# A change to a kernel

A Trainium2 kernel in Tile for eight cores. Each change is traced through the code before it is run; then its result is given, and at the end why.

## The inputs

From the reference program:

~~~python
kernel_name = 'mk_sandwich_d1_jaxref_r4_050e3d'
_drawn_inputs = setup_float32
def setup_float32(seed: int=0):
    np.random.seed(seed)
    _w = jnp.asarray
    def _L0_attn_setup():
        import jax, jax.numpy as jnp
        import numpy as np
        H = 1024
        D = H // 4
        key = jax.random.key(0)
        k1, k2, k3, k4, k5 = jax.random.split(key, 5)
        x = jax.random.normal(k1, (4, 1024, H), dtype=jnp.float32)
        s_in = 1.0 / np.sqrt(H)
        Wqkv = jax.random.normal(k2, (H, 3 * D), dtype=jnp.float32) * s_in
        bqkv = jax.random.normal(k3, (3 * D,), dtype=jnp.float32) * 0.01
        Wo = jax.random.normal(k4, (D, H), dtype=jnp.float32) * (1.0 / np.sqrt(D))
        bo = jax.random.normal(k5, (H,), dtype=jnp.float32) * 0.01
        return {'x': x, 'Wqkv': Wqkv, 'bqkv': bqkv, 'Wo': Wo, 'bo': bo}
    _L0_attn_in = _L0_attn_setup()
    def _L0_ffn_setup():
        import jax, jax.numpy as jnp
        import numpy as np
        D = 1024
        F = 2752
        B, S = (4, 512)
        key = jax.random.key(0)
        k_x, k_g, k_u, k_d = jax.random.split(key, 4)
        scale = 0.02
        return {'x': jax.random.normal(k_x, (B, S, D), dtype=jnp.float32), 'W_gate': jax.random.normal(k_g, (F, D), dtype=jnp.float32) * scale, 'W_up': jax.random.normal(k_u, (F, D), dtype=jnp.float32) * scale, 'W_down': jax.random.normal(k_d, (D, F), dtype=jnp.float32) * scale}
    _L0_ffn_in = _L0_ffn_setup()
    _d = {'L0_attn_x': _L0_attn_in['x'], 'L0_attn_Wqkv': _L0_attn_in['Wqkv'], 'L0_attn_bqkv': _L0_attn_in['bqkv'], 'L0_attn_Wo': _L0_attn_in['Wo'], 'L0_attn_bo': _L0_attn_in['bo'], 'L0_ffn_W_gate': _L0_ffn_in['W_gate'], 'L0_ffn_W_up': _L0_ffn_in['W_up'], 'L0_ffn_W_down': _L0_ffn_in['W_down']}
    _x0 = _d['L0_attn_x']
    _d['L0_attn_x'] = jax.random.normal(jax.random.fold_in(jax.random.key(0), 1), (1, 2048, 1024), dtype=_x0.dtype)
    del _x0
    return _d
def setup_float32(seed=0):
    import zlib
    import numpy as np
    out = dict(_drawn_inputs(seed))
    spreads = {}
    factors = {}
    for name, (base, spread) in spreads.items():
        noise = np.random.default_rng([zlib.crc32(name.encode()), seed]).standard_normal(out[name].shape)
        drawn = base * np.exp(spread * noise) if base else spread * noise
        out[name] = jnp.asarray(drawn.astype(out[name].dtype))
    for name, factor in factors.items():
        out[name] = (out[name] * factor).astype(out[name].dtype)
    return out
def setup_inputs():
    return {k: jnp.asarray(v).astype(jnp.bfloat16) for k, v in setup_float32(0).items()}
~~~

## The kernel

This version passes the check below.

~~~python
import contextlib
from concourse import mybir
from concourse.libnrt import get_dma_mask_from_physical, logical_to_physical_core_id
from concourse.libnrt import PhysicalAddress
from concourse.masks import make_identity
BF = mybir.dt.bfloat16
F32 = mybir.dt.float32
ACT = mybir.ActivationFunctionType
ALU = mybir.AluOpType
AX = mybir.AxisListType
CORES = ("core_a", "core_b", "hbm")
GROUP = [list(range(8))]
P = 128
NT = 22
C1 = 10
D1 = 11
EPS = 1e-5
OUT_ENGINES = 8
def input_shard_spec():
    return {
        "L0_attn_x": (None, CORES, None),
        "L0_ffn_W_gate": (None, CORES),
        "L0_ffn_W_up": (None, CORES),
        "L0_ffn_W_down": (CORES, None),
    }
def route_to_first(arm):
    first = arm.logical - arm.logical % 8
    dst = logical_to_physical_core_id(first, arm.node_id_4 & 1, trn_type="TRN2")
    mask = get_dma_mask_from_physical(arm.pa.phys, dst)
    taken = [e for e in range(16) if mask >> e & 1][-OUT_ENGINES:]
    assert len(taken) == OUT_ENGINES
    pa = PhysicalAddress.from_phys(dst, node_id=arm.node_id_4)
    return pa, sum(1 << e for e in taken)
def kernel(tc, ins, outs):
    nc = tc.nc
    out = outs[0]
    x_in = ins["L0_attn_x"]
    wqkv_in, bqkv_in = ins["L0_attn_Wqkv"], ins["L0_attn_bqkv"]
    wo_in, bo_in = ins["L0_attn_Wo"], ins["L0_attn_bo"]
    wg_in, wu_in, wd_in = ins["L0_ffn_W_gate"], ins["L0_ffn_W_up"], ins["L0_ffn_W_down"]
    ET = mybir.EngineType
    def after(inst, earlier, why):
        tc.add_manual_dep(inst.ins, earlier.ins.name,
                          mybir.DependencyInfo(mybir.DependencyClass.Sync, mybir.DependencyReason.DATA), reason=why)
    es = contextlib.ExitStack()
    with es:
        keep = es.enter_context(tc.sbuf_pool(name="keep", bufs=1))
        natp = es.enter_context(tc.sbuf_pool(name="natp", bufs=1))
        ps_s = es.enter_context(tc.psum_pool(name="ps_s", bufs=4))
        ps_t = es.enter_context(tc.psum_pool(name="ps_t", bufs=2))
        ps_a = es.enter_context(tc.psum_pool(name="ps_a", bufs=2))
        ev_g = keep.tile([P, 8, 2752], BF, name="ev_g")
        ev_u = keep.tile([P, 8, 2752], BF, name="ev_u")
        ev_d = keep.tile([P, 8, NT, P], BF, name="ev_d")
        ev_k = keep.tile([P, 8, 2, 256], BF, name="ev_k")
        ev_v = keep.tile([P, 8, 2, 256], BF, name="ev_v")
        wt1 = keep.tile([P, 2, D1 * P], BF, name="wt1")
        wt2 = keep.tile([P, 2, 1472], BF, name="wt2")
        nat2 = keep.tile([P, NT * P], BF, name="nat2")
        wo = keep.tile([P, 2, 1024], BF, name="wo")
        xb = keep.tile([P, 2, 1024], BF, name="xb")
        qt = keep.tile([P, 2, 256], BF, name="qt")
        vst = keep.tile([P, 2, 256], BF, name="vst")
        bo2 = keep.tile([2, 1024], BF, name="bo2")
        bv = keep.tile([P, 256], BF, name="bv")
        bqk_b = keep.tile([P, 4], BF, name="bqk_b")
        bqk = keep.tile([P, 4], F32, name="bqk")
        ident = keep.tile([P, P], BF, name="ident")
        mhalf = keep.tile([P, 1], F32, name="mhalf")
        stats = keep.tile([P, 2, 12], F32, name="stats")
        mv = keep.tile([P, 2, 3, 2], F32, name="mv")
        rs = keep.tile([P, 2, 3, 1], F32, name="rs")
        mx = keep.tile([P, 2, 7], F32, name="mx")
        sm = keep.tile([P, 2, 8], F32, name="sm")
        hl = keep.tile([P, 2, 2], BF, name="hl")
        nat0 = natp.tile([P, NT * P], BF, tag="n0", name="nat0")
        nat1 = natp.tile([P, NT * P], BF, tag="n1", name="nat1")
        xn = wt2[:, :, 0:1024]
        es.enter_context(tc.manual_schedule(engines={ET.PE, ET.Activation, ET.DVE, ET.Pool, ET.SP}))
        def flat(ap):
            return ap.rearrange("p a b -> p (a b)")
        def load_nat(dst, src, c):
            j0, j1 = (0, C1) if c == 0 else (C1, 21)
            done = nc.sync.dma_start(out=dst[:, j0 * P:j1 * P].rearrange("p (j d) -> p j d", j=j1 - j0),
                                     in_=src[0:2688, :].rearrange("(p j) d -> p j d", j=21)[:, j0:j1, :])
            if c == 1:
                nc.sync.dma_start(out=dst[0:64, 2688:2816], in_=src[2688:2752, :])
            return done
        def ln_finish(t, i, extra=None):
            if extra is None:
                nc.vector.tensor_scalar_add(stats[:, t, 2:3], stats[:, t, 2:3], 1024.0 * EPS)
            else:
                nc.vector.tensor_tensor(out=stats[:, t, 2:3], in0=stats[:, t, 2:3], in1=extra, op=ALU.add)
            nc.vector.bn_aggr(mv[:, t, i, :], stats[:, t, :])
            nc.gpsimd.tensor_tensor(out=rs[:, t, i, :], in0=mv[:, t, i, 1:2], in1=mhalf[:], op=ALU.pow)
        def ln_half(t, h, src):
            nc.vector.bn_stats(stats[:, t, 6 * h:6 * h + 6], src)
        def transpose8(dst, src_blocks, copies, pool=ps_t, tag="pt"):
            n = len(src_blocks) // len(copies)
            pt = pool.tile([P, 8, P], BF, tag=tag, name="pt")
            for j, s in enumerate(src_blocks):
                nc.tensor.transpose(pt[:, j, :], s, ident[:])
            for i, copy in enumerate(copies):
                copy(dst[:, i * n:(i + 1) * n, :], pt[:, i * n:(i + 1) * n, :])
        coll = tc.collective(
            replica_groups=GROUP, shared_outs=[ev_k[:], ev_v[:], ev_g[:], ev_u[:], ev_d[:]], sems=8)
        def bcast(i, dst, src):
            inc = cc.remote_dma_broadcast_einops(dst, src, remote_sem=cc.sems[i], repeat="R p f -> S p R f")
            cc.wait_inc(cc.sems[i], inc, acquire=[dst])
        with tc.sbuf_pool(name="early", bufs=1) as ep:
            wqkv = ep.tile([P, 8, 768], BF, name="wqkv")
            xnT = ep.tile([P, 8, 256], BF, name="xnT")
            kst = ep.tile([P, 2, 256], BF, name="kst")
            wq_src = wqkv_in.rearrange("(k p) f -> p k f", p=P)
            def load_w(c):
                nc.sync.dma_start(out=wqkv[:, :, c * 256:(c + 1) * 256], in_=wq_src[:, :, c * 256:(c + 1) * 256])
            for t in range(2):
                for eng, hs in ((nc.sync, slice(0, 512)), (nc.scalar, slice(512, 1024))):
                    eng.dma_start(out=xb[:, t, hs], in_=x_in[0, t * P:(t + 1) * P, hs])
            load_w(1)
            load_nat(nat0, wg_in, 0)
            load_w(0)
            load_w(2)
            load_nat(nat1, wu_in, 0)
            load_nat(nat0, wg_in, 1)
            wo_load = nc.sync.dma_start(out=wo[:], in_=wo_in.rearrange("(k p) c -> p k c", p=P))
            u2_load = load_nat(nat1, wu_in, 1)
            d_load = nc.sync.dma_start(out=nat2[:, 0:2752], in_=wd_in[:, :])
            nc.scalar.dma_start(out=bqk_b[:], in_=bqkv_in[0:512].rearrange("(k p) -> p k", p=P))
            nc.scalar.dma_start(out=bv[:], in_=bqkv_in[512:768].unsqueeze(0).broadcast_to([P, 256]))
            nc.scalar.dma_start(out=bo2[:], in_=bo_in[:].unsqueeze(0).broadcast_to([2, 1024]))
            nc.vector.memset(kst[:], 0.0)
            warm = ps_s.tile([P, 512], F32, tag="s", name="warm")
            def warm_up(n):
                for i in range(n):
                    nc.tensor.matmul(warm[:], lhsT=kst[:, 0, 0:P], rhs=flat(kst[:]), start=True, stop=True)
            warm_up(15)
            make_identity(nc, ident[:])
            nc.gpsimd.memset(mhalf[:], -0.5)
            cc = coll.__enter__()
            ln_half(0, 0, xb[:, 0, 0:512])
            ln_half(0, 1, xb[:, 0, 512:1024])
            ln_half(1, 0, xb[:, 1, 0:512])
            ln_finish(0, 0)
            ln_half(1, 1, xb[:, 1, 512:1024])
            ln_finish(1, 0)
            nc.gpsimd.tensor_copy(bqk[:], bqk_b[:])
            for t in range(2):
                nc.vector.tensor_scalar(out=xn[:, t, :], in0=xb[:, t, :], scalar1=mv[:, t, 0, 0:1],
                                        scalar2=rs[:, t, 0, :], op0=ALU.subtract, op1=ALU.mult)
            for t in range(2):
                transpose8(xnT[:, :, t * P:(t + 1) * P], [xn[:, t, k * P:(k + 1) * P] for k in range(8)],
                           [nc.vector.tensor_copy])
            def gu_part(slot, natt, c, copy, pool=ps_t, tag="pt"):
                lo, hi = (0, C1) if c == 0 else (C1, NT)
                for j0 in range(lo, hi, 8):
                    j1 = min(j0 + 8, hi)
                    pt = pool.tile([P, 8, P], BF, tag=tag, name="pt")
                    for j in range(j0, j1):
                        if j < 21:
                            nc.tensor.transpose(pt[:, j - j0, :], natt[:, j * P:(j + 1) * P], ident[:])
                        else:
                            nc.tensor.transpose(pt[:, j - j0, 0:64], natt[0:64, j * P:(j + 1) * P], ident[0:64, 0:64])
                    n = min(j1 * P, 2752) - j0 * P
                    done = copy(slot[:, (j0 - lo) * P:(j0 - lo) * P + n], flat(pt[:])[:, 0:n])
                return done
            def gu_send(slot, sem, ev, c):
                lo, hi = (0, C1) if c == 0 else (C1, NT)
                w = min(hi * P, 2752) - lo * P
                bcast(sem, ev[:, :, lo * P:lo * P + w], slot[:, 0:w])
            gu_part(wt1[:, 0, :], nat0, 0, nc.scalar.copy, ps_a, "acc")
            def proj_T(dst, col0, bias0, pool, tag):
                for dh in range(2):
                    ps = pool.tile([P, 256], F32, tag=tag, name="ps")
                    for k in range(8):
                        nc.tensor.matmul(ps[:], lhsT=wqkv[:, k, col0 + dh * P:col0 + (dh + 1) * P],
                                         rhs=xnT[:, k, :], start=(k == 0), stop=(k == 7))
                    last = nc.scalar.activation(dst[:, dh, :], ps[:], ACT.Identity,
                                                bias=bqk[:, bias0 + dh:bias0 + dh + 1])
                return last
            kdone = proj_T(kst, 256, 2, ps_s, "s")
            after(wo_load, kdone, "K first")
            bcast(0, ev_k[:].rearrange("p r a b -> p r (a b)"), flat(kst[:]))
            proj_T(qt, 0, 0, ps_s, "s")
            for t in range(2):
                vps = ps_a.tile([P, 256], F32, tag="acc", name="vps")
                for k in range(8):
                    nc.tensor.matmul(vps[:], lhsT=xnT[:, k, t * P:(t + 1) * P],
                                     rhs=wqkv[:, k, 512:768], start=(k == 0), stop=(k == 7))
                nc.vector.tensor_tensor(out=vst[:, t, :], in0=vps[:], in1=bv[:], op=ALU.add)
            bcast(1, ev_v[:].rearrange("p r a b -> p r (a b)"), flat(vst[:]))
            gu_send(wt1[:, 0, :], 2, ev_g, 0)
        lp = es.enter_context(tc.sbuf_pool(name="late", bufs=1, reuse_waits="tile"))
        prT = lp.tile([P, 16, P], BF, tag="prT", name="prT")
        oT = lp.tile([P, 2, P], BF, name="oT")
        denT = lp.tile([2, P], BF, name="denT")
        att = [None, None]
        x2 = [None, None]
        def one_bank():
            return ps_s.tile([P, 512], F32, tag="s", name="s")
        def scores(t, i):
            s = one_bank()
            for dh in range(2):
                nc.tensor.matmul(s[:], lhsT=qt[:, dh, t * P:(t + 1) * P], rhs=ev_k[:, 2 * i:2 * i + 2, dh, :],
                                 start=(dh == 0), stop=(dh == 1))
            return s
        def row_max(t, i, s):
            nc.vector.reduce_max(mx[:, t, i:i + 1], s[:], axis=AX.X)
            if i == 1:
                nc.vector.tensor_scalar(out=mx[:, t, 4:5], in0=mx[:, t, 0:1], scalar1=mx[:, t, 1:2],
                                        scalar2=-1.0 / 16.0, op0=ALU.max, op1=ALU.mult)
            elif i > 1:
                nc.vector.scalar_tensor_tensor(out=mx[:, t, 8 - i:9 - i], in0=mx[:, t, i:i + 1], scalar=-1.0 / 16.0,
                                               in1=mx[:, t, 4:5] if i == 2 else mx[:, t, 6:7],
                                               op0=ALU.mult, op1=ALU.min)
        def exps(t, c, s):
            pr = lp.tile([P, 1024], BF, tag="pr", bufs=2, name="pr")
            for b in range(2):
                i = 2 * c + b
                nc.scalar.activation(pr[:, b * 512:(b + 1) * 512], s[i][:], ACT.Exp, bias=mx[:, t, 4 + c:5 + c],
                                     scale=1.0 / 16.0, accum_out=sm[:, t, i:i + 1])
            return pr
        def rescale(t, pr):
            nc.vector.tensor_scalar_mul(pr[:], pr[:], sm[:, t, 4:5])
        def factor(t):
            nc.scalar.activation(sm[:, t, 4:5], mx[:, t, 4:5], ACT.Exp, bias=mx[:, t, 5:6], scale=-1.0)
        def filler(n, pool=ps_t, tag="pt"):
            pt = pool.tile([P, 512], F32, tag=tag, name="filler")
            for i in range(n):
                nc.tensor.matmul(pt[:], lhsT=qt[:, 0, 0:P], rhs=flat(qt[:]), start=True, stop=True)
        def prob_T(g, pr, copies, pool=ps_t, tag="pt"):
            transpose8(prT[:, 8 * g:8 * g + 8, :], [pr[:, j * P:(j + 1) * P] for j in range(8)], copies, pool, tag)
        def denominators(t):
            den, part = sm[:, t, 5:6], sm[:, t, 7:8]
            nc.vector.tensor_tensor(out=part, in0=sm[:, t, 2:3], in1=sm[:, t, 3:4], op=ALU.add)
            nc.vector.tensor_tensor(out=den, in0=sm[:, t, 0:1], in1=sm[:, t, 1:2], op=ALU.add)
            yield
            nc.vector.scalar_tensor_tensor(out=den, in0=den, scalar=sm[:, t, 4:5], in1=part,
                                           op0=ALU.mult, op1=ALU.add)
            yield
            nc.vector.tensor_copy(hl[:, t, 0:1], den)
            nc.vector.scalar_tensor_tensor(out=sm[:, t, 6:7], in0=den, scalar=1024.0 * EPS, in1=den,
                                           op0=ALU.mult, op1=ALU.mult)
            yield
            nc.vector.tensor_tensor(out=hl[:, t, 1:2], in0=den, in1=hl[:, t, 0:1], op=ALU.subtract)
            yield
        def den_row(t, copy, pool=ps_t, tag="pt"):
            dps = pool.tile([P, P], F32, tag=tag, name="dps")
            nc.tensor.matmul(dps[0:2, :], lhsT=hl[:, t, :], rhs=ident[:], start=True, stop=True)
            copy(denT[:], dps[0:2, :])
        def values(ops, copies):
            for dh in range(2):
                for kb in range(16):
                    nc.tensor.matmul(ops[dh], lhsT=ev_v[:, kb // 2, kb % 2, dh * P:(dh + 1) * P],
                                     rhs=prT[:, kb, :], start=(kb == 0), stop=(kb == 15))
            for dh in range(2):
                copies[dh](oT[:, dh, :], ops[dh])
        def project(z):
            for h in range(2):
                nc.tensor.matmul(z[h], lhsT=denT[:], rhs=bo2[:, h * 512:(h + 1) * 512], start=True, stop=False)
            for h in range(2):
                hs = slice(h * 512, (h + 1) * 512)
                for dh in range(2):
                    nc.tensor.matmul(z[h], lhsT=oT[:, dh, :], rhs=wo[:, dh, hs], start=False, stop=(dh == 1))
            return z
        def norm_steps(t, z):
            for h in range(2):
                ln_half(t, h, z[h])
            ln_finish(t, 1, extra=sm[:, t, 6:7])
            yield "normed"
            x2[t] = lp.tile([P, 1024], F32, name=f"x2_{t}")
            for h in range(2):
                hs = slice(h * 512, (h + 1) * 512)
                nc.vector.scalar_tensor_tensor(out=x2[t][:, hs], in0=z[h], scalar=rs[:, t, 1, :],
                                               in1=xb[:, t, hs], op0=ALU.mult, op1=ALU.add)
                yield "residual"
                ln_half(t, h, x2[t][:, hs])
                yield "moments"
            ln_finish(t, 2)
            yield "scaled"
            xn2 = lp.tile([P, 1024], BF, tag="pr", bufs=2, name="xn2")
            nc.vector.tensor_scalar(out=xn2[:], in0=x2[t][:], scalar1=mv[:, t, 2, 0:1],
                                    scalar2=rs[:, t, 2, :], op0=ALU.subtract, op1=ALU.mult)
            yield "applied"
            if t == 0:
                att[0] = lp.tile([P, 8, P], BF, name="xn2T0")
            else:
                att[1] = n1b[:, D1 * P:D1 * P + 1024].rearrange("p (k r) -> p k r", k=8)
            transpose8(att[t][:, :, :], [xn2[:, k * P:(k + 1) * P] for k in range(8)],
                       [nc.vector.tensor_copy, nc.scalar.copy])
            nc.vector.tensor_scalar(out=mx[:, t, 0:1], in0=mv[:, t, 1, 0:1], scalar1=rs[:, t, 1, :],
                                    scalar2=-1.0, op0=ALU.mult, op1=ALU.mult)
            nc.scalar.activation(x2[t][:], x2[t][:], ACT.Identity, bias=mx[:, t, 0:1])
            yield
        sA, prA, sB, prB = [], [], [], []
        for i in range(4):
            sA.append(scores(0, i))
            row_max(0, i, sA[i])
            if i == 3:
                factor(0)
            if i % 2:
                prA.append(exps(0, i // 2, sA))
        u1 = gu_part(wt1[:, 1, :], nat1, 0, nc.scalar.copy, ps_a, "acc")
        gu_send(wt1[:, 1, :], 3, ev_u, 0)
        after(u2_load, u1, "K, V first")
        filler(3)
        for i in range(2):
            sB.append(scores(1, i))
        rescale(0, prA[0])
        for g in range(2):
            prob_T(g, prA[g], [nc.vector.tensor_copy])
        for i in range(2, 4):
            sB.append(scores(1, i))
        den0, den1 = denominators(0), denominators(1)
        next(den0)
        row_max(1, 0, sB[0])
        next(den0)
        row_max(1, 1, sB[1])
        next(den0)
        next(den0)
        row_max(1, 2, sB[2])
        values([ps_a.tile([P, P], F32, tag="acc", name="ops")[:] for _ in range(2)],
               [nc.scalar.copy, nc.vector.tensor_copy])
        den_row(0, nc.vector.tensor_copy)
        prB.append(exps(1, 0, sB))
        row_max(1, 3, sB[3])
        factor(1)
        prB.append(exps(1, 1, sB))
        zA = project([ps_t.tile([P, 512], F32, tag="pt", name="z")[:] for _ in range(2)])
        chain0 = norm_steps(0, zA)
        next(chain0)
        rescale(1, prB[0])
        for g in range(2):
            prob_T(g, prB[g], [nc.scalar.copy], ps_a, "acc")
        for _ in den1:
            next(chain0)
        filler(2, ps_a, "acc")
        opsB = [one_bank()[:, 0:P] for _ in range(2)]
        values(opsB, [nc.scalar.copy, nc.scalar.copy])
        den_row(1, nc.scalar.copy, ps_a, "acc")
        zB = project([one_bank()[:] for _ in range(2)])
        chain1 = norm_steps(1, zB)
        for _ in chain0:
            pass
        gu_part(wt2[:, 0, :], nat0, 1, nc.scalar.copy)
        gu_send(wt2[:, 0, :], 4, ev_g, 1)
        ht = natp.tile([P, NT * P], BF, tag="n0", name="ht")
        n1b = natp.tile([P, NT * P], BF, tag="n1", name="n1b")
        def hid(t, j):
            return n1b[:, j * P:(j + 1) * P] if t == 1 and j < C1 else ht[:, j * P:(j + 1) * P]
        def gate_up(t, jp):
            gu = ps_a.tile([P, 4, P], F32, tag="acc", name="gu")
            for q, ev in ((0, ev_g), (2, ev_u)):
                for jj in range(2):
                    j = jp + jj
                    f0 = min(j * P, 2752 - P)
                    for k in range(8):
                        nc.tensor.matmul(gu[:, q + jj, :], lhsT=ev[:, k, f0:f0 + P],
                                         rhs=att[t][:, k, :], start=(k == 0), stop=(k == 7))
            th = lp.tile([P, 2, P], F32, tag="th", bufs=2, name="th")
            src = n1b if t == 1 and jp < C1 else ht
            dst = src[:, jp * P:(jp + 2) * P].rearrange("p (a b) -> p a b", b=P)
            nc.scalar.activation(th[:], gu[:, 0:2, :], ACT.Tanh, scale=0.5)
            nc.vector.scalar_tensor_tensor(out=th[:], in0=th[:], scalar=1.0, in1=gu[:, 0:2, :],
                                           op0=ALU.add, op1=ALU.mult)
            nc.vector.tensor_tensor(out=dst, in0=th[:], in1=gu[:, 2:4, :], op=ALU.mult)
        def d_part(c):
            lo, hi = (0, D1) if c == 0 else (D1, NT)
            if c == 1:
                nc.vector.memset(wt1[0:64, c, 10 * P:11 * P], 0.0)
            for j0 in range(lo, hi, 8):
                j1 = min(j0 + 8, hi)
                pt = ps_t.tile([P, 8, P], BF, tag="pt", name="pt")
                for j in range(j0, j1):
                    if j < 21:
                        src = nat2[:, 0:2688].rearrange("d (p j) -> d j p", j=21)[:, j, :]
                        nc.tensor.transpose(pt[:, j - j0, :], src, ident[:])
                    else:
                        nc.tensor.transpose(pt[:, j - j0, :], nat2[:, 2624:2752], ident[:])
                full = min(j1, 21) - j0
                nc.scalar.mul(wt1[:, c, (j0 - lo) * P:(j0 - lo + full) * P], flat(pt[:, 0:full, :]), 0.5)
                if j1 == NT:
                    nc.scalar.mul(wt1[64:P, c, 10 * P:11 * P], pt[64:P, full, :], 0.5)
            bcast(6 + c, ev_d[:, :, lo:hi, :].rearrange("p r t d -> p r (t d)"), wt1[:, c, :])
        def down(t):
            y = []
            for h in range(2):
                y.append(ps_s.tile([P, 512], F32, tag="s", name="y"))
                for j in range(NT):
                    nc.tensor.matmul(y[h][:], lhsT=hid(t, j),
                                     rhs=ev_d[:, 4 * h:4 * h + 4, j, :], start=(j == 0), stop=(j == NT - 1))
                ln_half(t, h, y[h][:])
            return y
        def finish_steps(t, y):
            ln_finish(t, 0)
            zy = lp.tile([P, 1024], F32, tag="prT", name="zy")
            nc.vector.tensor_scalar_mul(mx[:, t, 1:2], mv[:, t, 0, 0:1], -1.0)
            nc.vector.tensor_scalar(out=zy[:, 0:512], in0=y[0][:], scalar1=mv[:, t, 0, 0:1], scalar2=None,
                                    op0=ALU.subtract)
            nc.scalar.activation(zy[:, 512:1024], y[1][:], ACT.Identity, bias=mx[:, t, 1:2])
            yield
            yo = lp.tile([P, 1024], BF, tag="pr", bufs=2, name="yo")
            orow = out[0].rearrange("(r t p) d -> t p r d", r=8, t=2)[t]
            quarters = [slice(q * 256, (q + 1) * 256) for q in range(4)]
            for qs in quarters:
                nc.vector.scalar_tensor_tensor(out=yo[:, qs], in0=zy[:, qs], scalar=rs[:, t, 0, :],
                                               in1=x2[t][:, qs], op0=ALU.mult, op1=ALU.add)
            lands = [ev_k[:, :, 0, :], ev_k[:, :, 1, :], ev_v[:, :, 0, :], ev_v[:, :, 1, :]]
            with tc.collective(replica_groups=GROUP, shared_outs=[ev_k[:], ev_v[:]], sems=4,
                               alternate_barrier_sems=True) as co:
                for arm in tc.SwitchCoreId([ET.Pool], n=256):
                    pa, mask = route_to_first(arm)
                    rank = arm.logical % 8
                    for q, qs in enumerate(quarters):
                        co.remote_dma(lands[q][:, rank], yo[:, qs], remote_sem=co.sems[q],
                                      pid=pa.pnc, routing_id=pa.rid, dma_engine_mask=mask)
                    if rank == 0:
                        for q in range(4):
                            co.wait_inc(co.sems[q], 8 * OUT_ENGINES, acquire=[lands[q]])
            for q, qs in enumerate(quarters):
                nc.sync.dma_start(out=orow[:, :, qs], in_=lands[q])
            yield
        for jp in range(0, C1, 2):
            next(chain1, None)
            gate_up(0, jp)
            if jp == 6:
                gu_part(wt2[:, 1, :], nat1, 1, nc.scalar.copy)
                gu_send(wt2[:, 1, :], 5, ev_u, 1)
        for _ in chain1:
            pass
        for jp in range(0, C1, 2):
            gate_up(1, jp)
            if jp == 2:
                d_part(0)
            if jp == 6:
                d_part(1)
                coll.__exit__(None, None, None)
        for jp in range(C1, NT, 2):
            gate_up(0, jp)
        fin0 = finish_steps(0, down(0))
        for jp in range(C1, NT, 2):
            next(fin0, None)
            gate_up(1, jp)
        for _ in finish_steps(1, down(1)):
            pass
~~~

## The check

Each version is built for the chip and then run in the instruction-level simulator with its race detector on. The run must end, and the outputs must be finite and agree with the reference within bounds. A version can fail by a data race, a semaphore race, a deadlock, NaN or inf, wrong values, a read of memory that it has not written, or a refusal by the build. The simulator fills memory that was never written with NaN and refuses most reads of bytes that still belong to an earlier tile. Tile gives a tile its slot at its first write; tiles of one tag take their slots in the order in which the code first writes them, while other ready work may be reordered; a deadlock over slots is found when the kernel is built. The race detector takes semaphore waits and drains, with what follows from them, as order. Queue order serves between TensorE's matmuls and transposes, except in the row-tile case below; on another engine it does not order a compute instruction's write after an earlier compute instruction's read, whatever the distance. It also counts as data races, when nothing orders them, two engines on one PSUM bank and 32-partition quadrant, reads included; two matmuls from different row tiles of one tiling mode into one bank and quadrant; and two Pool instructions in which different Q7 cores both read or both write the same 16 partitions, the cores being counted from each operand's start partition. A wait on an engine's compute instruction covers its earlier compute instructions. Most reads of SBUF or PSUM bytes last written under another tensor's name are refused, padding included.

## Change 1, to the kernel above

~~~diff
--- before.py
+++ after.py
@@ -12,7 +12,7 @@
 GROUP = [list(range(8))]
 P = 128
 NT = 22
-C1 = 10
+CH = [0, 8, 14, 22]
 D1 = 11
 EPS = 1e-5
 OUT_ENGINES = 8
@@ -55,7 +55,7 @@
         ev_k = keep.tile([P, 8, 2, 256], BF, name="ev_k")
         ev_v = keep.tile([P, 8, 2, 256], BF, name="ev_v")
         wt1 = keep.tile([P, 2, D1 * P], BF, name="wt1")
-        wt2 = keep.tile([P, 2, 1472], BF, name="wt2")
+        wt2 = keep.tile([P, 2, D1 * P], BF, name="wt2")
         nat2 = keep.tile([P, NT * P], BF, name="nat2")
         wo = keep.tile([P, 2, 1024], BF, name="wo")
         xb = keep.tile([P, 2, 1024], BF, name="xb")
@@ -73,6 +73,7 @@
         mx = keep.tile([P, 2, 7], F32, name="mx")
         sm = keep.tile([P, 2, 8], F32, name="sm")
         hl = keep.tile([P, 2, 2], BF, name="hl")
+        cv = keep.tile([P, 2, 4], F32, name="cv")
         nat0 = natp.tile([P, NT * P], BF, tag="n0", name="nat0")
         nat1 = natp.tile([P, NT * P], BF, tag="n1", name="nat1")
         xn = wt2[:, :, 0:1024]
@@ -80,21 +81,23 @@
         def flat(ap):
             return ap.rearrange("p a b -> p (a b)")
         def load_nat(dst, src, c):
-            j0, j1 = (0, C1) if c == 0 else (C1, 21)
+            j0, j1 = CH[c], min(CH[c + 1], 21)
             done = nc.sync.dma_start(out=dst[:, j0 * P:j1 * P].rearrange("p (j d) -> p j d", j=j1 - j0),
                                      in_=src[0:2688, :].rearrange("(p j) d -> p j d", j=21)[:, j0:j1, :])
-            if c == 1:
+            if c == 2:
                 nc.sync.dma_start(out=dst[0:64, 2688:2816], in_=src[2688:2752, :])
             return done
-        def ln_finish(t, i, extra=None):
-            if extra is None:
+        def ln_half(t, h, src, eps=None):
+            nc.vector.bn_stats(stats[:, t, 6 * h:6 * h + 6], src)
+            if h == 0 and eps is None:
                 nc.vector.tensor_scalar_add(stats[:, t, 2:3], stats[:, t, 2:3], 1024.0 * EPS)
-            else:
-                nc.vector.tensor_tensor(out=stats[:, t, 2:3], in0=stats[:, t, 2:3], in1=extra, op=ALU.add)
+            elif h == 0:
+                nc.vector.tensor_tensor(out=stats[:, t, 2:3], in0=stats[:, t, 2:3], in1=eps, op=ALU.add)
+        def inv_sqrt(dst, src):
+            nc.gpsimd.tensor_tensor(out=dst, in0=src, in1=mhalf[:], op=ALU.pow)
+        def ln_finish(t, i):
             nc.vector.bn_aggr(mv[:, t, i, :], stats[:, t, :])
-            nc.gpsimd.tensor_tensor(out=rs[:, t, i, :], in0=mv[:, t, i, 1:2], in1=mhalf[:], op=ALU.pow)
-        def ln_half(t, h, src):
-            nc.vector.bn_stats(stats[:, t, 6 * h:6 * h + 6], src)
+            inv_sqrt(rs[:, t, i, :], mv[:, t, i, 1:2])
         def transpose8(dst, src_blocks, copies, pool=ps_t, tag="pt"):
             n = len(src_blocks) // len(copies)
             pt = pool.tile([P, 8, P], BF, tag=tag, name="pt")
@@ -103,7 +106,7 @@
             for i, copy in enumerate(copies):
                 copy(dst[:, i * n:(i + 1) * n, :], pt[:, i * n:(i + 1) * n, :])
         coll = tc.collective(
-            replica_groups=GROUP, shared_outs=[ev_k[:], ev_v[:], ev_g[:], ev_u[:], ev_d[:]], sems=8)
+            replica_groups=GROUP, shared_outs=[ev_k[:], ev_v[:], ev_g[:], ev_u[:], ev_d[:]], sems=10)
         def bcast(i, dst, src):
             inc = cc.remote_dma_broadcast_einops(dst, src, remote_sem=cc.sems[i], repeat="R p f -> S p R f")
             cc.wait_inc(cc.sems[i], inc, acquire=[dst])
@@ -123,8 +126,10 @@
             load_w(2)
             load_nat(nat1, wu_in, 0)
             load_nat(nat0, wg_in, 1)
+            load_nat(nat1, wu_in, 1)
             wo_load = nc.sync.dma_start(out=wo[:], in_=wo_in.rearrange("(k p) c -> p k c", p=P))
-            u2_load = load_nat(nat1, wu_in, 1)
+            late_load = load_nat(nat0, wg_in, 2)
+            load_nat(nat1, wu_in, 2)
             d_load = nc.sync.dma_start(out=nat2[:, 0:2752], in_=wd_in[:, :])
             nc.scalar.dma_start(out=bqk_b[:], in_=bqkv_in[0:512].rearrange("(k p) -> p k", p=P))
             nc.scalar.dma_start(out=bv[:], in_=bqkv_in[512:768].unsqueeze(0).broadcast_to([P, 256]))
@@ -152,7 +157,7 @@
                 transpose8(xnT[:, :, t * P:(t + 1) * P], [xn[:, t, k * P:(k + 1) * P] for k in range(8)],
                            [nc.vector.tensor_copy])
             def gu_part(slot, natt, c, copy, pool=ps_t, tag="pt"):
-                lo, hi = (0, C1) if c == 0 else (C1, NT)
+                lo, hi = CH[c], CH[c + 1]
                 for j0 in range(lo, hi, 8):
                     j1 = min(j0 + 8, hi)
                     pt = pool.tile([P, 8, P], BF, tag=tag, name="pt")
@@ -165,7 +170,7 @@
                     done = copy(slot[:, (j0 - lo) * P:(j0 - lo) * P + n], flat(pt[:])[:, 0:n])
                 return done
             def gu_send(slot, sem, ev, c):
-                lo, hi = (0, C1) if c == 0 else (C1, NT)
+                lo, hi = CH[c], CH[c + 1]
                 w = min(hi * P, 2752) - lo * P
                 bcast(sem, ev[:, :, lo * P:lo * P + w], slot[:, 0:w])
             gu_part(wt1[:, 0, :], nat0, 0, nc.scalar.copy, ps_a, "acc")
@@ -243,41 +248,59 @@
                                            op0=ALU.mult, op1=ALU.mult)
             yield
             nc.vector.tensor_tensor(out=hl[:, t, 1:2], in0=den, in1=hl[:, t, 0:1], op=ALU.subtract)
+            nc.vector.tensor_scalar_mul(part, sm[:, t, 6:7], -1.0 / 1024.0)
             yield
         def den_row(t, copy, pool=ps_t, tag="pt"):
             dps = pool.tile([P, P], F32, tag=tag, name="dps")
             nc.tensor.matmul(dps[0:2, :], lhsT=hl[:, t, :], rhs=ident[:], start=True, stop=True)
             copy(denT[:], dps[0:2, :])
-        def values(ops, copies):
+        def values(ops, copies, first=0, between=None):
             for dh in range(2):
-                for kb in range(16):
+                for i in range(16):
+                    kb = (first + i) % 16
+                    if between is not None and dh == 1 and i == 12:
+                        between()
                     nc.tensor.matmul(ops[dh], lhsT=ev_v[:, kb // 2, kb % 2, dh * P:(dh + 1) * P],
-                                     rhs=prT[:, kb, :], start=(kb == 0), stop=(kb == 15))
+                                     rhs=prT[:, kb, :], start=(i == 0), stop=(i == 15))
             for dh in range(2):
                 copies[dh](oT[:, dh, :], ops[dh])
         def project(z):
             for h in range(2):
-                nc.tensor.matmul(z[h], lhsT=denT[:], rhs=bo2[:, h * 512:(h + 1) * 512], start=True, stop=False)
-            for h in range(2):
                 hs = slice(h * 512, (h + 1) * 512)
+                nc.tensor.matmul(z[h], lhsT=denT[:], rhs=bo2[:, hs], start=True, stop=False)
                 for dh in range(2):
                     nc.tensor.matmul(z[h], lhsT=oT[:, dh, :], rhs=wo[:, dh, hs], start=False, stop=(dh == 1))
             return z
         def norm_steps(t, z):
+            x2[t] = lp.tile([P, 1024], F32, name=f"x2_{t}")
+            r1, mean1 = rs[:, t, 1, :], mv[:, t, 1, 0:1]
             for h in range(2):
-                ln_half(t, h, z[h])
-            ln_finish(t, 1, extra=sm[:, t, 6:7])
+                ln_half(t, h, z[h], eps=sm[:, t, 6:7])
+                yield "moments"
+            ln_finish(t, 1)
             yield "normed"
-            x2[t] = lp.tile([P, 1024], F32, name=f"x2_{t}")
             for h in range(2):
                 hs = slice(h * 512, (h + 1) * 512)
-                nc.vector.scalar_tensor_tensor(out=x2[t][:, hs], in0=z[h], scalar=rs[:, t, 1, :],
+                nc.vector.scalar_tensor_tensor(out=x2[t][:, hs], in0=z[h], scalar=mean1, in1=xb[:, t, hs],
+                                               op0=ALU.subtract, op1=ALU.mult, accum_out=cv[:, t, h:h + 1])
+                yield "products"
+            nc.vector.tensor_scalar(out=cv[:, t, 2:3], in0=cv[:, t, 0:1], scalar1=cv[:, t, 1:2],
+                                    scalar2=2.0 / 1024.0, op0=ALU.add, op1=ALU.mult)
+            nc.vector.tensor_scalar_add(cv[:, t, 3:4], mv[:, t, 0, 1:2], 1.0)
+            yield "cov"
+            nc.vector.scalar_tensor_tensor(out=cv[:, t, 2:3], in0=r1, scalar=sm[:, t, 7:8], in1=cv[:, t, 2:3],
+                                           op0=ALU.mult, op1=ALU.add)
+            nc.vector.scalar_tensor_tensor(out=mv[:, t, 2, 0:1], in0=mean1, scalar=r1, in1=mv[:, t, 0, 0:1],
+                                           op0=ALU.mult, op1=ALU.add)
+            yield "small"
+            nc.vector.scalar_tensor_tensor(out=mv[:, t, 2, 1:2], in0=cv[:, t, 2:3], scalar=r1, in1=cv[:, t, 3:4],
+                                           op0=ALU.mult, op1=ALU.add)
+            inv_sqrt(rs[:, t, 2, :], mv[:, t, 2, 1:2])
+            for h in range(2):
+                hs = slice(h * 512, (h + 1) * 512)
+                nc.vector.scalar_tensor_tensor(out=x2[t][:, hs], in0=z[h], scalar=r1,
                                                in1=xb[:, t, hs], op0=ALU.mult, op1=ALU.add)
                 yield "residual"
-                ln_half(t, h, x2[t][:, hs])
-                yield "moments"
-            ln_finish(t, 2)
-            yield "scaled"
             xn2 = lp.tile([P, 1024], BF, tag="pr", bufs=2, name="xn2")
             nc.vector.tensor_scalar(out=xn2[:], in0=x2[t][:], scalar1=mv[:, t, 2, 0:1],
                                     scalar2=rs[:, t, 2, :], op0=ALU.subtract, op1=ALU.mult)
@@ -285,13 +308,14 @@
             if t == 0:
                 att[0] = lp.tile([P, 8, P], BF, name="xn2T0")
             else:
-                att[1] = n1b[:, D1 * P:D1 * P + 1024].rearrange("p (k r) -> p k r", k=8)
+                att[1] = n1b[:, CH[2] * P:CH[2] * P + 1024].rearrange("p (k r) -> p k r", k=8)
             transpose8(att[t][:, :, :], [xn2[:, k * P:(k + 1) * P] for k in range(8)],
                        [nc.vector.tensor_copy, nc.scalar.copy])
             nc.vector.tensor_scalar(out=mx[:, t, 0:1], in0=mv[:, t, 1, 0:1], scalar1=rs[:, t, 1, :],
                                     scalar2=-1.0, op0=ALU.mult, op1=ALU.mult)
+            yield "transposed"
             nc.scalar.activation(x2[t][:], x2[t][:], ACT.Identity, bias=mx[:, t, 0:1])
-            yield
+            yield "shifted"
         sA, prA, sB, prB = [], [], [], []
         for i in range(4):
             sA.append(scores(0, i))
@@ -302,7 +326,7 @@
                 prA.append(exps(0, i // 2, sA))
         u1 = gu_part(wt1[:, 1, :], nat1, 0, nc.scalar.copy, ps_a, "acc")
         gu_send(wt1[:, 1, :], 3, ev_u, 0)
-        after(u2_load, u1, "K, V first")
+        after(late_load, u1, "K, V first")
         filler(3)
         for i in range(2):
             sB.append(scores(1, i))
@@ -318,36 +342,44 @@
         row_max(1, 1, sB[1])
         next(den0)
         next(den0)
+        values([ps_a.tile([P, P], F32, tag="acc", name="ops")[:] for _ in range(2)],
+               [nc.scalar.copy, nc.vector.tensor_copy], between=lambda: den_row(0, nc.vector.tensor_copy))
+        prB.append(exps(1, 0, sB))
         row_max(1, 2, sB[2])
-        values([ps_a.tile([P, P], F32, tag="acc", name="ops")[:] for _ in range(2)],
-               [nc.scalar.copy, nc.vector.tensor_copy])
-        den_row(0, nc.vector.tensor_copy)
-        prB.append(exps(1, 0, sB))
+        zA = project([ps_t.tile([P, 512], F32, tag="pt", name="z")[:] for _ in range(2)])
+        chain0, chain1 = norm_steps(0, zA), None
         row_max(1, 3, sB[3])
         factor(1)
         prB.append(exps(1, 1, sB))
-        zA = project([ps_t.tile([P, 512], F32, tag="pt", name="z")[:] for _ in range(2)])
-        chain0 = norm_steps(0, zA)
-        next(chain0)
+        def run(chain, to):
+            while next(chain, to) != to:
+                pass
+        run(chain0, "normed")
+        gu_part(wt2[:, 0, :], nat0, 1, nc.scalar.copy, ps_a, "acc")
+        prob_T(1, prB[1], [nc.scalar.copy], ps_a, "acc")
         rescale(1, prB[0])
-        for g in range(2):
-            prob_T(g, prB[g], [nc.scalar.copy], ps_a, "acc")
-        for _ in den1:
-            next(chain0)
-        filler(2, ps_a, "acc")
+        prob_T(0, prB[0], [nc.scalar.copy], ps_a, "acc")
+        gu_send(wt2[:, 0, :], 5 - 1, ev_g, 1)
+        next(den1)
+        run(chain0, "products")
+        next(den1)
+        run(chain0, "products")
+        next(den1)
+        run(chain0, "cov")
+        next(den1)
+        run(chain0, "residual")
+        gu_part(wt2[:, 1, :], nat1, 1, nc.scalar.copy, ps_a, "acc")
         opsB = [one_bank()[:, 0:P] for _ in range(2)]
-        values(opsB, [nc.scalar.copy, nc.scalar.copy])
+        values(opsB, [nc.scalar.copy, nc.scalar.copy], first=8)
         den_row(1, nc.scalar.copy, ps_a, "acc")
         zB = project([one_bank()[:] for _ in range(2)])
         chain1 = norm_steps(1, zB)
-        for _ in chain0:
-            pass
-        gu_part(wt2[:, 0, :], nat0, 1, nc.scalar.copy)
-        gu_send(wt2[:, 0, :], 4, ev_g, 1)
+        run(chain0, "transposed")
+        gu_send(wt2[:, 1, :], 5, ev_u, 1)
         ht = natp.tile([P, NT * P], BF, tag="n0", name="ht")
         n1b = natp.tile([P, NT * P], BF, tag="n1", name="n1b")
         def hid(t, j):
-            return n1b[:, j * P:(j + 1) * P] if t == 1 and j < C1 else ht[:, j * P:(j + 1) * P]
+            return n1b[:, j * P:(j + 1) * P] if t == 1 and j < CH[2] else ht[:, j * P:(j + 1) * P]
         def gate_up(t, jp):
             gu = ps_a.tile([P, 4, P], F32, tag="acc", name="gu")
             for q, ev in ((0, ev_g), (2, ev_u)):
@@ -358,7 +390,7 @@
                         nc.tensor.matmul(gu[:, q + jj, :], lhsT=ev[:, k, f0:f0 + P],
                                          rhs=att[t][:, k, :], start=(k == 0), stop=(k == 7))
             th = lp.tile([P, 2, P], F32, tag="th", bufs=2, name="th")
-            src = n1b if t == 1 and jp < C1 else ht
+            src = n1b if t == 1 and jp < CH[2] else ht
             dst = src[:, jp * P:(jp + 2) * P].rearrange("p (a b) -> p a b", b=P)
             nc.scalar.activation(th[:], gu[:, 0:2, :], ACT.Tanh, scale=0.5)
             nc.vector.scalar_tensor_tensor(out=th[:], in0=th[:], scalar=1.0, in1=gu[:, 0:2, :],
@@ -367,7 +399,7 @@
         def d_part(c):
             lo, hi = (0, D1) if c == 0 else (D1, NT)
             if c == 1:
-                nc.vector.memset(wt1[0:64, c, 10 * P:11 * P], 0.0)
+                nc.vector.memset(wt2[0:64, c, 10 * P:11 * P], 0.0)
             for j0 in range(lo, hi, 8):
                 j1 = min(j0 + 8, hi)
                 pt = ps_t.tile([P, 8, P], BF, tag="pt", name="pt")
@@ -378,10 +410,10 @@
                     else:
                         nc.tensor.transpose(pt[:, j - j0, :], nat2[:, 2624:2752], ident[:])
                 full = min(j1, 21) - j0
-                nc.scalar.mul(wt1[:, c, (j0 - lo) * P:(j0 - lo + full) * P], flat(pt[:, 0:full, :]), 0.5)
+                nc.scalar.mul(wt2[:, c, (j0 - lo) * P:(j0 - lo + full) * P], flat(pt[:, 0:full, :]), 0.5)
                 if j1 == NT:
-                    nc.scalar.mul(wt1[64:P, c, 10 * P:11 * P], pt[64:P, full, :], 0.5)
-            bcast(6 + c, ev_d[:, :, lo:hi, :].rearrange("p r t d -> p r (t d)"), wt1[:, c, :])
+                    nc.scalar.mul(wt2[64:P, c, 10 * P:11 * P], pt[64:P, full, :], 0.5)
+            bcast(8 + c, ev_d[:, :, lo:hi, :].rearrange("p r t d -> p r (t d)"), wt2[:, c, :])
         def down(t):
             y = []
             for h in range(2):
@@ -395,51 +427,62 @@
             ln_finish(t, 0)
             zy = lp.tile([P, 1024], F32, tag="prT", name="zy")
             nc.vector.tensor_scalar_mul(mx[:, t, 1:2], mv[:, t, 0, 0:1], -1.0)
-            nc.vector.tensor_scalar(out=zy[:, 0:512], in0=y[0][:], scalar1=mv[:, t, 0, 0:1], scalar2=None,
-                                    op0=ALU.subtract)
+            quarters = [slice(q * 256, (q + 1) * 256) for q in range(4)]
+            for qs in quarters[:2]:
+                nc.vector.tensor_scalar(out=zy[:, qs], in0=y[0][:, qs], scalar1=mv[:, t, 0, 0:1], scalar2=None,
+                                        op0=ALU.subtract)
             nc.scalar.activation(zy[:, 512:1024], y[1][:], ACT.Identity, bias=mx[:, t, 1:2])
             yield
             yo = lp.tile([P, 1024], BF, tag="pr", bufs=2, name="yo")
             orow = out[0].rearrange("(r t p) d -> t p r d", r=8, t=2)[t]
-            quarters = [slice(q * 256, (q + 1) * 256) for q in range(4)]
             for qs in quarters:
                 nc.vector.scalar_tensor_tensor(out=yo[:, qs], in0=zy[:, qs], scalar=rs[:, t, 0, :],
                                                in1=x2[t][:, qs], op0=ALU.mult, op1=ALU.add)
             lands = [ev_k[:, :, 0, :], ev_k[:, :, 1, :], ev_v[:, :, 0, :], ev_v[:, :, 1, :]]
-            with tc.collective(replica_groups=GROUP, shared_outs=[ev_k[:], ev_v[:]], sems=4,
+            parts = [(0, 0, 64), (0, 64, P), (1, 0, P), (2, 0, P), (3, 0, P)]
+            with tc.collective(replica_groups=GROUP, shared_outs=[ev_k[:], ev_v[:]], sems=len(parts),
                                alternate_barrier_sems=True) as co:
                 for arm in tc.SwitchCoreId([ET.Pool], n=256):
                     pa, mask = route_to_first(arm)
                     rank = arm.logical % 8
-                    for q, qs in enumerate(quarters):
-                        co.remote_dma(lands[q][:, rank], yo[:, qs], remote_sem=co.sems[q],
+                    for i, (q, p0, p1) in enumerate(parts):
+                        co.remote_dma(lands[q][p0:p1, rank], yo[p0:p1, quarters[q]], remote_sem=co.sems[i],
                                       pid=pa.pnc, routing_id=pa.rid, dma_engine_mask=mask)
                     if rank == 0:
-                        for q in range(4):
-                            co.wait_inc(co.sems[q], 8 * OUT_ENGINES, acquire=[lands[q]])
-            for q, qs in enumerate(quarters):
-                nc.sync.dma_start(out=orow[:, :, qs], in_=lands[q])
-            yield
-        for jp in range(0, C1, 2):
-            next(chain1, None)
-            gate_up(0, jp)
-            if jp == 6:
-                gu_part(wt2[:, 1, :], nat1, 1, nc.scalar.copy)
-                gu_send(wt2[:, 1, :], 5, ev_u, 1)
-        for _ in chain1:
-            pass
-        for jp in range(0, C1, 2):
-            gate_up(1, jp)
-            if jp == 2:
-                d_part(0)
-            if jp == 6:
-                d_part(1)
-                coll.__exit__(None, None, None)
-        for jp in range(C1, NT, 2):
-            gate_up(0, jp)
+                        for i, (q, p0, p1) in enumerate(parts):
+                            co.wait_inc(co.sems[i], 8 * OUT_ENGINES, acquire=[lands[q][p0:p1]])
+            for q, p0, p1 in parts:
+                nc.sync.dma_start(out=orow[p0:p1, :, quarters[q]], in_=lands[q][p0:p1])
+            yield
+        def gate_up_chunk(t, c, between=()):
+            between = list(between)
+            for jp in range(CH[c], CH[c + 1], 2):
+                gate_up(t, jp)
+                if between:
+                    between.pop(0)()
+            for rest in between:
+                rest()
+        def steps(chain, n):
+            def go():
+                for _ in range(n):
+                    next(chain, None)
+            return go
+        def third_g():
+            gu_part(wt1[:, 0, :], nat0, 2, nc.scalar.copy)
+            gu_send(wt1[:, 0, :], 6, ev_g, 2)
+        def third_u():
+            gu_part(wt1[:, 1, :], nat1, 2, nc.scalar.copy)
+            gu_send(wt1[:, 1, :], 7, ev_u, 2)
+        steps(chain1, 3)()
+        gate_up_chunk(0, 0, [steps(chain1, 4), steps(chain1, 3), steps(chain1, 1), steps(chain1, 1)])
+        steps(chain0, 9)()
+        gate_up_chunk(1, 0, [third_g, third_u, steps(chain1, 9)])
+        gate_up_chunk(0, 1, [lambda: d_part(0)])
+        gate_up_chunk(1, 1, [lambda: d_part(1)])
+        coll.__exit__(None, None, None)
+        gate_up_chunk(0, 2)
         fin0 = finish_steps(0, down(0))
-        for jp in range(C1, NT, 2):
-            next(fin0, None)
-            gate_up(1, jp)
+        next(fin0)
+        gate_up_chunk(1, 2, [steps(fin0, 1), steps(fin0, 9)])
         for _ in finish_steps(1, down(1)):
             pass
~~~

### Trace

1. The diff, in order.
- `C1 = 10` becomes `CH = [0, 8, 14, 22]`. `wt2` goes to `[P, 2, D1 * P]`, and `cv` is new (32 bytes per partition).
- `load_nat`, `gu_part` and `gu_send` take three chunks.
- `ln_half` now adds eps, and `inv_sqrt` is split out of `ln_finish`.
- `sems` goes from 8 to 10.
- The loads are reordered, and `late_load` is ordered after `u1`.
- `denominators` fills `part` a second time. `values` gains `first` and `between`, and `project` is reordered.
- `norm_steps` takes x2's moments from a covariance in `cv`.
- `att[1]` moves to `n1b[:, 1792:2816]`, and `hid` switches at block 14.
- `d_part` writes `wt2` and uses semaphores 8 and 9.
- `finish_steps` sends five parts.
- The tail is rebuilt on `gate_up_chunk`, with `third_g` and `third_u` inside `gate_up_chunk(1, 0, ...)`.

2. Chunk arithmetic. Chunk 0 is blocks 0 to 7, 1024 columns. Chunk 1 is blocks 8 to 13, 768 columns. Chunk 2 is blocks 14 to 21, 2752 - 1792 = 960 columns. Each needs one `pt` of 8 x 128. In chunk 2, seven full blocks and 64 columns give 896 + 64 = 960, exactly the `n` copied, so nothing unwritten is read. The slots hold 1408 columns. `xn` uses 0:1024 of each `wt2` half, which fits.

3. Semaphores of the first collective: K 0, V 1, gate 2, 4 and 6, up 3, 5 and 7, down 8 and 9. That is ten distinct indices for `sems=10`. `5 - 1` is 4, used once. No index is shared.

4. Is the covariance variance right? `sm[:, t, 6:7]` is 1024·EPS·den², and `part` becomes -EPS·den². `ln_finish(t, 1)` yields V = var + EPS·den² and r1 = V^-0.5. Then `cv[2]` = 2·cov, next r1·part + 2·cov, and the last step gives r1²·part + 2·cov·r1 + (var_x + EPS) + 1. Since r1²·var = 1 + r1²·part, this is var(x2) + EPS. The mean is mean1·r1 + mean_x. `den1` is run four times before `norm_steps(1, zB)` reads `part`. The operands are one PSUM tensor `z[h]` beside the SBUF tensor `xb`; the Trainium skill's PSUM page allows VectorE one tensor input from PSUM. The values hold.

5. Are the `pr` slots in order? Tag `pr` has two: prA[0], prA[1], prB[0], prB[1], then `xn2` for t = 0. `xn2` needs prB[0] released, and its `prob_T(0, ...)` is issued before `run(chain0, "transposed")`. That tag advances.

6. PSUM of the middle part: `zA` holds both `ps_t` slots until chain0's "residual" steps. In between, `gu_part` for `wt2[:, 0, :]`, `prob_T` and `gu_part` for `wt2[:, 1, :]` all go to `ps_a` with tag `acc`. `den_row(0)` takes a `ps_t` slot before `zA` does and frees it by its copy. `opsB` and `zB` use `ps_s`, whose earlier `sB` tiles were read by `exps`. No circle appears there.

7. Next, `natp`, with `bufs=1`: `nat0` and `ht` share tag `n0`, and `nat1` and `n1b` share tag `n1`. `ht` gets its slot at its first write, which needs `nat0` released, and the release follows every access of `nat0`. Before the change, the last read of `nat0` was `gu_part(wt2[:, 0, :], nat0, 1, ...)`, ahead of any `gate_up`. The last read of `nat1` came at `jp == 6`, when chain1 had not yet reached its transposes into `n1b`. Where do the last reads lie now?

8. `nat0`: `third_g` runs `gu_part(wt1[:, 0, :], nat0, 2, nc.scalar.copy)`. It is popped after the first `gate_up(1, 0)`, in the `gate_up_chunk(1, 0, ...)` call. Earlier stands `gate_up_chunk(0, 0, ...)`, with jp = 0, 2, 4, 6. Its first trip ends in `nc.vector.tensor_tensor(out=dst, ...)`, where `dst` is `ht[:, 0:256]`. So the first write of `ht` is traced before the last read of `nat0`.

9. Can other order save it? `tc.manual_schedule` names PE, Activation, DVE, Pool and SP, so each of those keeps the written order. DVE's write of `ht` waits for `nat0`'s release. The release waits for the `third_g` transposes on TensorE. Does TensorE reach them regardless? `gu` is `ps_a` tag `acc` with two slots. Trip jp = 0 takes one, jp = 2 the other, and jp = 4 needs the first back. That slot is read as `gu[:, 2:4, :]` by the very `tensor_tensor` that waits for `ht`. TensorE therefore stops at jp = 4 of chunk (0, 0), well before `third_g`. The circle closes: `ht` write, `nat0` release, `third_g` transposes, jp = 4 matmuls, `gu` slot, `ht` write.

10. `nat1` shows the same. The steps of chain1 are 3 (moments, moments, normed), 4 (products twice, cov, small), 3 (residual twice, applied), then 1, "transposed". That last one follows `gate_up(0, 4)` and copies into `att[1]`, a part of `n1b`. `third_u` reads `nat1` later, after `gate_up(1, 2)`. `gate_up(1, 0)`'s matmuls read `att[1]` and precede `third_u` on TensorE. This second circle needs no PSUM slot at all.

11. Could the late read instead be a read of another tile's bytes? That would need `nat0` released before `third_g`. The release counts all accessors, those of `third_g` and `third_u` included, so the new tile is held back rather than let in.

12. The rest, briefly. `parts` has five entries for `sems=len(parts)`, each waited at 8 x 8 = 64, and the two half-partition pieces have their own semaphores. `att[1]` ends at 1792 + 1024 = 2816, the end of `n1b`, and `hid(1, j)` uses `n1b` only below 1792. `gate_up` of chunk 2 for t = 1 overwrites `ht` after `down(0)` in program order. Nothing here comes before the circle.

13. Weighing: the arithmetic, semaphores and shapes close. The two `natp` tags do not: both new tiles are first written before the old tiles' last reads, with engine order fixed. This holds on every schedule and is found when slots are assigned at build. The forecast is a deadlock over slots, `ht` against `nat0` and `n1b` against `nat1`.

Verdict before the run: it deadlocks (chance of passing: 4 in 100).

### Result

The version deadlocked.

~~~text
concourse.bass_interp.DeadlockException: Deadlock detected!
Tile ht_574 (needed by I-618, InstTensorTensor from kernel.py::398) is waiting for a slot of tag 'n0' of pool 'natp' (bufs=1); all of that tag's slots are held by nat0_134.
Tile gu_668 (needed by I-669, InstMatmult from kernel.py::390) is waiting for a slot of tag 'acc' of pool 'ps_a' (bufs=2); all of that tag's slots are held by gu_582, gu_625.
If the tiles on a line above must be live at the same time, raise bufs= for their tag or give some of them another tag.
Core 0, ins I-619, InstTensorScalarPtr from kernel.py::284 deadlocked waiting for instruction I-618, InstTensorTensor from kernel.py::398 to start in instruction I-619
Core 0, ins I-620, InstTensorScalarPtr from kernel.py::284 deadlocked waiting for instruction I-619, InstTensorScalarPtr from kernel.py::284 to start in instruction I-620
Core 0, ins I-621, InstTensorScalarPtr from kernel.py::287 deadlocked waiting for instruction I-620, InstTensorScalarPtr from kernel.py::284 to complete in instruction I-621
Core 0, ins I-621, InstTensorScalarPtr from kernel.py::287 deadlocked waiting for instruction I-619, InstTensorScalarPtr from kernel.py::284 to complete in instruction I-621
Core 0, ins I-622, InstTensorScalarPtr from kernel.py::289 deadlocked waiting for instruction I-621, InstTensorScalarPtr from kernel.py::287 to start in instruction I-622
Core 0, ins I-623, InstTensorScalarPtr from kernel.py::291 deadlocked waiting for instruction I-621, InstTensorScalarPtr from kernel.py::287 to complete in instruction I-623
Core 0, ins I-623, InstTensorScalarPtr from kernel.py::291 deadlocked waiting for instruction I-622, InstTensorScalarPtr from kernel.py::289 to start in instruction I-623
Core 0, ins I-624, InstTensorScalarPtr from kernel.py::293 deadlocked waiting for instruction I-623, InstTensorScalarPtr from kernel.py::291 to start in instruction I-624
[cut]
~~~

## Trying a fix

Steps 8 and 9 found it: I-618, the first `ht` write, waits for tag `n0`, held by `nat0_134` until `third_g`; `gu_668` waits behind `gu_582` and `gu_625`. Step 10's `nat1`/`n1b` slip is the same. The fix tried here puts both third-chunk reads before their successor's first write.

~~~diff
--- before.py
+++ after.py
@@ -475,7 +475,8 @@
             gu_send(wt1[:, 1, :], 7, ev_u, 2)
         steps(chain1, 3)()
-        gate_up_chunk(0, 0, [steps(chain1, 4), steps(chain1, 3), steps(chain1, 1), steps(chain1, 1)])
+        third_g()
+        gate_up_chunk(0, 0, [steps(chain1, 4), steps(chain1, 3), third_u, steps(chain1, 1), steps(chain1, 1)])
         steps(chain0, 9)()
-        gate_up_chunk(1, 0, [third_g, third_u, steps(chain1, 9)])
+        gate_up_chunk(1, 0, [steps(chain1, 9)])
         gate_up_chunk(0, 1, [lambda: d_part(0)])
         gate_up_chunk(1, 1, [lambda: d_part(1)])
~~~

`third_g` now ends the reads of `nat0` before `gate_up(0, 0)` writes `ht`. `third_u` ends those of `nat1` after `gate_up(0, 4)`, before chain1's "transposed" step writes `n1b`. No tile grows. `att[1]` is still ready before `gate_up(1, 0)`. Both parts use free `ps_t` slots and wait only for loads and the earlier `wt1` sends. The remaining risk is the untested tail: five half and full sends, and the covariance. Chance of passing: 80 in 100.

The patched version passed the check.

The pass confirms that reading `nat0` and `nat1` to the end before `ht` and `n1b` are first written closes the slot wait; the patched version was not run on a chip. The patch cures the fault. It gives up the placement of `third_g` and `third_u` among the `gate_up(1, ...)` trips. `third_u` could also stand elsewhere before chain1's "transposed" step. The move of `third_u` was not tested alone.

## Why change 1 failed

Tile gives a tile its slot at its first write, and with `bufs=1` that needs the tag's earlier tile released, which comes after all of its accesses, reads included. `tc.manual_schedule` fixes the order on each engine, so a later read cannot be brought forward. In the passing kernel the last read of `nat0` stood ahead of every `gate_up`, and that of `nat1` ahead of the first write of `n1b`.

The build stops while the instructions are being ordered, so no program exists and nothing reaches a chip.

The trace in hindsight. The forecast was right, and by the right cause. Steps 8 and 9 decided it.

Step 5 is false in "`xn2` needs prB[0] released": tag `pr` has two slots, and `prob_T(1, prB[1], ...)` is issued before `prob_T(0, prB[0], ...)`, so `prB[1]`'s release also serves.

Step 10's second circle (`n1b` against `nat1`) is not named by the printed part of the message and was not run separately. The patched version lacks it, since `third_u` now precedes the "transposed" step. Its pass also covers step 4's variance algebra, step 3's ten semaphores and step 12's five parts, whose lines it leaves unchanged.

To carry over. When a change moves reads of an old tile later, and a new tile needs its slot (with `bufs=1`, the next tile of the tag), ask whether the old tile's last read can be reached without the new tile's first write. Follow the written order of each manually scheduled engine, and count both the data waits between the two, as in step 10, and the waits for other slots, such as `gu`'s in PSUM.
